# A change to a kernel

A Trainium2 kernel in Tile. Each change is traced through the code before it is run; then its result is given, and at the end why.

## The inputs

From the reference program:

~~~python
kernel_name = 'mk_xattn_seq_d2_seqx_r4_306c3e'
~~~

The reference program's inputs, by name, type and shape:

~~~text
x: float32 [128, 128, 256]
ctx_1024: float32 [128, 128, 256]
L0_xattn_ln1_g: float32 [256]
L0_xattn_ln1_b: float32 [256]
L0_xattn_sa_wq: float32 [256, 256]
L0_xattn_sa_bq: float32 [256]
L0_xattn_sa_wk: float32 [256, 256]
L0_xattn_sa_bk: float32 [256]
L0_xattn_sa_wv: float32 [256, 256]
L0_xattn_sa_bv: float32 [256]
L0_xattn_sa_wo: float32 [256, 256]
L0_xattn_sa_bo: float32 [256]
L0_xattn_ln2_g: float32 [256]
L0_xattn_ln2_b: float32 [256]
L0_xattn_ca_wq: float32 [256, 256]
L0_xattn_ca_bq: float32 [256]
L0_xattn_ca_wk: float32 [256, 256]
L0_xattn_ca_bk: float32 [256]
L0_xattn_ca_wv: float32 [256, 256]
L0_xattn_ca_bv: float32 [256]
L0_xattn_ca_wo: float32 [256, 256]
L0_xattn_ca_bo: float32 [256]
L0_xattn_ln3_g: float32 [256]
L0_xattn_ln3_b: float32 [256]
L0_xattn_fc1_w: float32 [256, 1024]
L0_xattn_fc1_b: float32 [1024]
L0_xattn_fc2_w: float32 [1024, 256]
L0_xattn_fc2_b: float32 [256]
L1_xattn_trans_W: float32 [512, 256]
L1_xattn_trans_b: float32 [256]
~~~

## The kernel

This version passes the check below. Lines that stand in the diff are not repeated here, as marked.

~~~python
from contextlib import ExitStack
import numpy as np
import concourse.bass as bass
import concourse.tile as tile
from concourse import mybir
from concourse._compat import with_exitstack
F32 = mybir.dt.float32
F32R = mybir.dt.float32r
BF16 = mybir.dt.bfloat16
F16 = mybir.dt.float16
AF = mybir.ActivationFunctionType
ALU = mybir.AluOpType
AX = mybir.AxisListType
P = 128
E = 256
H = 16
HD = 16
FF = 1024
EPS = 1e-5
G = 2
# ... lines 21 to 26 stand in the diff
    x_d, c_d = a["x"], a["ctx_1024"]
    NB = x_d.shape[0]
# ... lines 29 to 34 stand in the diff
    nc.sync.dma_start(ident, a["ident"])
    ident16 = cp.tile([P, P], BF16, name="ident16")
    nc.vector.tensor_copy(ident16, ident)
    ctab = cp.tile([P, P], F32, name="ctab")
    stab = cp.tile([P, P], F32, name="stab")
    ntab = cp.tile([P, P], F32, name="ntab")
    nc.sync.dma_start(ctab, a["rope_cos"])
    nc.sync.dma_start(stab, a["rope_sin"])
    nc.vector.tensor_scalar(ntab, stab, -1.0, None, ALU.mult)
    mhalf = cp.tile([P, G], F32, name="mhalf")
# ... lines 45 to 56 stand in the diff
        return t
# ... lines 58 to 185 stand in the diff
            nc.vector.bn_aggr(mv[:, b], st[:, b])
        nc.gpsimd.tensor_scalar(rs, mv[:, :, 1], EPS, None, ALU.add)
        nc.gpsimd.tensor_tensor(rs, rs, mhalf, ALU.pow)
        for b in range(G):
            nc.vector.tensor_scalar(xn[:, b], t[:, b], mv[:, b, 0:1], rs[:, b : b + 1], ALU.subtract, ALU.mult)
# ... lines 191 to 207 stand in the diff
            nc.vector.scalar_tensor_tensor(t1[:, m].rearrange("p (g t) -> p g t", g=G), src, bm, bc(ctab), ALU.add, ALU.mult)
            nc.vector.scalar_tensor_tensor(
# ... lines 210 to 309 stand in the diff
                [(aT[0][:, k, b * P : (b + 1) * P], aT[1][:, k, b * P : (b + 1) * P]) for k in range(2)],
# ... lines 311 to 348 stand in the diff
                    pf[:, m2, :],
# ... lines 350 to 395 stand in the diff
                po[:, b, :],
                [(x3T[0][:, k, bs], x3T[1][:, k, bs]) for k in range(2)] + [(tT[0][:, k, bs], tT[1][:, k, bs]) for k in range(2)],
# ... lines 398 to 409 stand in the diff
    "ln3_g", "ln3_b", "fc1_w", "fc1_b", "fc2_w", "fc2_b", "W", "b",
]
def _full(name):
    if name in ("x", "ctx_1024"):
        return name
    if name in ("W", "b"):
        return f"L1_xattn_trans_{name}"
    return f"L0_xattn_{name}"
def _constants():
    inv = (1.0 / 10000.0 ** (np.arange(0, HD, 2, dtype=np.float32) / np.float32(HD))).astype(np.float32)
    f = np.outer(np.arange(P, dtype=np.float32), inv).astype(np.float32)
    cos = np.repeat(np.cos(f).T.astype(np.float32), H, axis=0)
    sin = np.repeat(np.sin(f).T.astype(np.float32), H, axis=0)
    return {
        "ident": np.eye(P, dtype=np.float32),
        "rope_cos": np.ascontiguousarray(cos),
        "rope_sin": np.ascontiguousarray(sin),
    }
def kernel(**inputs):
    import concourse.bacc as _bacc
    from concourse.bass_utils import run_bass_kernel_spmd as _run
    nc = _bacc.Bacc("TRN2", target_bir_lowering=False, num_devices=1)
    arrays, args = {}, {}
    data = {n: np.ascontiguousarray(inputs[_full(n)]) for n in _INS}
    data.update(_constants())
    for name, arr in data.items():
        arrays[f"in_{name}_dram"] = arr
# ... lines 437 to 443 stand in the diff
~~~

## The check

Each version is built for the chip and then run in the instruction-level simulator with its race detector on. The run must end, and the outputs must be finite and agree with the reference within bounds. A version can fail by a data race, a semaphore race, a deadlock, NaN or inf, wrong values, a read of memory that it has not written, or a refusal by the build. The simulator fills memory that was never written with NaN and refuses most reads of bytes that still belong to an earlier tile. Tile gives a tile its slot at its first write; tiles of one tag take their slots in the order in which the code first writes them, while other ready work may be reordered; a deadlock over slots is found when the kernel is built.

## Change 1, to the kernel above

~~~diff
--- before.py
+++ after.py
@@ -21,6 +21,14 @@
 T = G * P
 NV = 49
 BIG = -1.0e30
+PB = {"s1": 1, "s2": 1, "av": 1, "pA": 1, "pC": 1, "pE": 2, "pF": 1}
+PTAG = {"A": "pA", "C": "pC", "E": "pE", "G": "pF", "F": "pF"}
+NBUF = {
+    "fA": 1, "fC": 2, "fE": 1, "fF": 2, "xnA": 1, "xnC": 1, "xnE": 1, "th": 1, "at0": 1, "at1": 1,
+    "t1A": 1, "t2A": 1, "t1C": 1, "t2C": 1, "partsA": 1, "partsC": 1,
+    "p": 3, "ph": 3, "pl": 3, "g": 2, "xt": 5, "ctC": 1, "ctF": 1, "st": 3, "v": 6,
+}
+SP = {"c": (0.0, 0.5), "f": (0.0, 0.5), "e": (0.5, 1.0), "a": (0.5, 1.0)}
 @with_exitstack
 def xattn_kernel(ctx: ExitStack, tc: tile.TileContext, a: dict, out: bass.AP):
     nc = tc.nc
@@ -29,6 +37,7 @@
     NG = NB // G
     cp = ctx.enter_context(tc.tile_pool(name="cp", bufs=1))
     wk = ctx.enter_context(tc.tile_pool(name="wk", bufs=2))
+    sp = ctx.enter_context(tc.tile_pool(name="sp", bufs=3))
     dr = ctx.enter_context(tc.tile_pool(name="dr", bufs=3, space=bass.MemoryType.DRAM))
     ps = ctx.enter_context(tc.tile_pool(name="ps", bufs=2, space=bass.MemoryType.PSUM))
     ident = cp.tile([P, P], F32, name="ident")
@@ -45,12 +54,14 @@
     nc.vector.memset(mhalf, -0.5)
     ones3 = cp.tile([3, P], BF16, name="ones3")
     nc.vector.memset(ones3, 1.0)
-    zero = cp.tile([P, 4, P], BF16, name="zero")
+    zero = wk.tile([P, P], BF16, name="zero", tag="ph", bufs=NBUF["ph"])
     nc.vector.memset(zero, 0.0)
-    mask_qk = cp.tile([P, 4, P], BF16, name="mask_qk")
-    mask_kq = cp.tile([P, 4, P], BF16, name="mask_kq")
-    nc.gpsimd.affine_select(mask_qk, zero, [[0, 4], [-1, P]], ALU.is_ge, BIG, base=0, channel_multiplier=1)
-    nc.gpsimd.affine_select(mask_kq, zero, [[0, 4], [1, P]], ALU.is_ge, BIG, base=0, channel_multiplier=-1)
+    mask_qk = cp.tile([P, P], BF16, name="mask_qk")
+    mask_kq = cp.tile([P, P], BF16, name="mask_kq")
+    nc.gpsimd.affine_select(mask_qk, zero, [[-1, P]], ALU.is_ge, BIG, base=0, channel_multiplier=1)
+    nc.gpsimd.affine_select(mask_kq, zero, [[1, P]], ALU.is_ge, BIG, base=0, channel_multiplier=-1)
+    mask_qk4 = mask_qk.rearrange("p (o t) -> p o t", o=1).broadcast_to((P, 4, P))
+    mask_kq4 = mask_kq.rearrange("p (o t) -> p o t", o=1).broadcast_to((P, 4, P))
     def col(name, src, n):
         t = cp.tile([P, n], F32, name=name)
         nc.sync.dma_start(t, src.rearrange("(k p) -> p k", p=P), allow_slow_non_contiguous=True)
@@ -58,128 +69,134 @@
     g1, b1 = col("g1", a["ln1_g"], 2), col("b1", a["ln1_b"], 2)
     g2, b2 = col("g2", a["ln2_g"], 2), col("b2", a["ln2_b"], 2)
     g3, b3 = col("g3", a["ln3_g"], 2), col("b3", a["ln3_b"], 2)
-    def load_w(src, k, n):
-        w = wk.tile([P, k, n], F32, name="wraw", tag="gh", bufs=1)
-        nc.sync.dma_start(w, src.rearrange("(k p) n -> p k n", p=P))
-        return w
-    def permuted(w):
-        wp = wk.tile([P, 2, E], F32, name="wp", tag="fl", bufs=3)
-        for k in range(2):
-            for m in range(2):
-                nc.vector.tensor_copy(
-                    wp[:, k, m * P : (m + 1) * P].rearrange("p (i h) -> p i h", i=8),
-                    w[:, k, :].rearrange("p (h m i) -> p m i h", h=H, m=2)[:, m],
-                )
-        return wp
-    def split_w(name, w, k, n, g=None, scale=None):
-        hi = cp.tile([P, k, n], F32R, name=f"{name}_h")
-        lo = cp.tile([P, k, n], F32R, name=f"{name}_l")
-        sc = w
-        if g is not None or scale is not None:
-            sc = wk.tile([P, k, n], F32, name="wsc", tag="gl", bufs=1)
-            for i in range(k):
-                nc.vector.tensor_scalar(
-                    sc[:, i], w[:, i], 1.0 if g is None else g[:, i : i + 1], scale or 1.0, ALU.mult, ALU.mult
-                )
-        nc.scalar.copy(hi, sc)
-        nc.vector.tensor_tensor(lo, sc, hi.bitcast(F32), ALU.subtract)
-        return hi, lo
-    def bias_cols(name, src_ap, w, n, lnb, scale, perm):
-        nt = n // P
-        bt = cp.tile([P, nt], F32, name=f"{name}_b")
-        if perm:
-            v = src_ap.rearrange("(h m i o) -> m i h o", h=H, m=2, o=1)
-            for m in range(2):
-                for i in range(8):
-                    nc.sync.dma_start(bt[i * 16 : (i + 1) * 16, m : m + 1], v[m, i], allow_slow_non_contiguous=True)
-        else:
-            nc.sync.dma_start(bt, src_ap.rearrange("(k p) -> p k", p=P), allow_slow_non_contiguous=True)
-        if lnb is not None:
-            acc = ps.tile([P, 512], F32, name="mm")
-            for m in range(nt):
-                for k in range(2):
-                    lhsT = w[:, k, m * P : (m + 1) * P]
-                    nc.tensor.matmul(acc[:, m : m + 1], lhsT, lnb[:, k : k + 1], start=(k == 0), stop=(k == 1))
-            nc.vector.tensor_tensor(bt, bt, acc[:, :nt], ALU.add)
-        if scale is not None:
-            nc.vector.tensor_scalar(bt, bt, scale, None, ALU.mult)
-        return bt
     def row_parts(name, src_row):
         n = src_row.shape[-1]
         parts = cp.tile([3, n], BF16, name=f"{name}_p")
         r = src_row
         for i in range(3):
-            p = wk.tile([1, n], BF16, name=f"{name}_p{i}", tag="ph")
+            p = wk.tile([1, n], BF16, name=f"{name}_p{i}", tag="ph", bufs=NBUF["ph"])
             nc.vector.tensor_copy(p, r)
             nc.sync.dma_start(parts[i : i + 1, :], p)
             if i < 2:
-                r2 = wk.tile([1, n], F32, name=f"{name}_r{i}", tag="tm", bufs=3)
+                r2 = wk.tile([1, n], F32, name=f"{name}_r{i}", tag="pl", bufs=NBUF["pl"])
                 nc.vector.tensor_tensor(r2, r, p, ALU.subtract)
                 r = r2
         return parts
     def row(name, src):
-        t = wk.tile([1, src.shape[0]], F32, name=name, tag="xt")
+        t = wk.tile([1, src.shape[0]], F32, name=name, tag="xt", bufs=NBUF["xt"])
         nc.sync.dma_start(t, src.rearrange("(o n) -> o n", o=1))
         return t
+    def sb(tag, shape, dtype, name):
+        return wk.tile(shape, dtype, name=name, tag=tag, bufs=NBUF[tag])
+    def pb(sg, shape, dtype=F32, name="mm"):
+        tag = PTAG.get(sg, sg)
+        return ps.tile(shape, dtype, name=name, tag=tag, bufs=PB[tag])
     W, B = {}, {}
-    for pre, g, b in (("sa", g1, b1), ("ca", g2, b2)):
-        for n in "qkv":
-            ln = pre == "sa" or n == "q"
-            w = load_w(a[f"{pre}_w{n}"], 2, E)
-            qk = n != "v"
-            scale = HD ** -0.5 if n == "q" else None
-            if qk:
-                w = permuted(w)
-            W[pre + n] = split_w(pre + n, w, 2, E, g if ln else None, scale)
-            B[pre + n] = bias_cols(pre + n, a[f"{pre}_b{n}"], w, E, b if ln else None, scale, qk)
-        w = load_w(a[f"{pre}_wo"], 2, E)
-        W[pre + "o"] = split_w(pre + "o", w, 2, E)
-        acc = ps.tile([P, 512], F32, name="mm")
-        for k in range(2):
-            nc.tensor.matmul(acc[:1, :E], B[pre + "v"][:, k : k + 1], w[:, k, :], start=(k == 0), stop=(k == 1))
-        bo = row(pre + "bo", a[f"{pre}_bo"])
-        nc.vector.tensor_tensor(bo, bo, acc[:1, :E], ALU.add)
-        B[pre + "o"] = row_parts(pre + "bo", bo)
-    w = load_w(a["fc1_w"], 2, FF)
-    W["f1"] = split_w("f1", w, 2, FF, g3)
-    B["f1"] = bias_cols("f1", a["fc1_b"], w, FF, b3, None, False)
-    w = load_w(a["fc2_w"], 8, E)
-    W["f2"] = split_w("f2", w, 8, E)
+    def prepare(name, src, kt, n, g=None, perm=False, scale=None, bias=None, lnb=None, row_bias=None):
+        hi = cp.tile([P, kt, n], F32R, name=f"{name}_h")
+        lo = cp.tile([P, kt, n], F32R, name=f"{name}_l")
+        nt = n // P
+        if bias is not None and row_bias is None:
+            bt = cp.tile([P, nt], F32, name=f"{name}_b")
+            if perm:
+                v = bias.rearrange("(h m i o) -> m i h o", h=H, m=2, o=1)
+                for m in range(2):
+                    for i in range(8):
+                        nc.sync.dma_start(bt[i * 16 : (i + 1) * 16, m : m + 1], v[m, i], allow_slow_non_contiguous=True)
+            else:
+                nc.sync.dma_start(bt, bias.rearrange("(k p) -> p k", p=P), allow_slow_non_contiguous=True)
+        acc = None
+        if lnb is not None or row_bias is not None:
+            acc = pb("E", [P, 512])
+        cw = min(n, 512)
+        for k in range(kt):
+            for c in range(0, n, cw):
+                raw = wk.tile([P, cw], F32, name="raw", tag="p", bufs=NBUF["p"])
+                nc.sync.dma_start(raw, src[k * P : (k + 1) * P, c : c + cw])
+                if perm:
+                    wp = wk.tile([P, cw], F32, name="wp", tag="t2C", bufs=NBUF["t2C"])
+                    for m in range(2):
+                        nc.vector.tensor_copy(
+                            wp[:, m * P : (m + 1) * P].rearrange("p (i h) -> p i h", i=8),
+                            raw.rearrange("p (h m i) -> p m i h", h=H, m=2)[:, m],
+                        )
+                    raw = wp
+                if lnb is not None:
+                    for m in range(cw // P):
+                        mc = k * nt + c // P + m
+                        nc.tensor.matmul(
+                            acc[:, mc : mc + 1], raw[:, m * P : (m + 1) * P], lnb[:, k : k + 1],
+                            start=True, stop=True,
+                        )
+                if row_bias is not None:
+                    nc.tensor.matmul(acc[:1, :n], row_bias[:, k : k + 1], raw, start=(k == 0), stop=(k == kt - 1))
+                sc = raw
+                if g is not None or scale is not None:
+                    sc = wk.tile([P, cw], F32, name="wsc", tag="gh", bufs=NBUF["g"])
+                    nc.vector.tensor_scalar(
+                        sc, raw, 1.0 if g is None else g[:, k : k + 1], scale or 1.0, ALU.mult, ALU.mult
+                    )
+                nc.scalar.copy(hi[:, k, c : c + cw], sc)
+                nc.vector.tensor_tensor(lo[:, k, c : c + cw], sc, hi[:, k, c : c + cw].bitcast(F32), ALU.subtract)
+        W[name] = (hi, lo)
+        if row_bias is not None:
+            r = row(name + "_r", bias)
+            nc.vector.tensor_tensor(r, r, acc[:1, :n], ALU.add)
+            B[name] = row_parts(name, r)
+        elif bias is not None:
+            if lnb is not None:
+                for k in range(kt):
+                    nc.vector.tensor_tensor(bt, bt, acc[:, k * nt : (k + 1) * nt], ALU.add)
+            if scale is not None:
+                nc.vector.tensor_scalar(bt, bt, scale, None, ALU.mult)
+            B[name] = bt
+    QS = HD ** -0.5
+    prepare("saq", a["sa_wq"], 2, E, g1, True, QS, a["sa_bq"], b1)
+    prepare("sak", a["sa_wk"], 2, E, g1, True, None, a["sa_bk"], b1)
+    prepare("sav", a["sa_wv"], 2, E, g1, False, None, a["sa_bv"], b1)
+    prepare("cak", a["ca_wk"], 2, E, None, True, None, a["ca_bk"])
+    prepare("cav", a["ca_wv"], 2, E, None, False, None, a["ca_bv"])
+    prepare("sao", a["sa_wo"], 2, E, bias=a["sa_bo"], row_bias=B["sav"])
+    prepare("caq", a["ca_wq"], 2, E, g2, True, QS, a["ca_bq"], b2)
+    prepare("cao", a["ca_wo"], 2, E, bias=a["ca_bo"], row_bias=B["cav"])
+    prepare("f1", a["fc1_w"], 2, FF, g3, False, None, a["fc1_b"], b3)
+    prepare("f2", a["fc2_w"], 8, E)
     B["f2"] = row_parts("f2b", row("f2r", a["fc2_b"]))
-    w = load_w(a["W"], 4, E)
-    W["t"] = split_w("t", w, 4, E)
+    prepare("t", a["W"], 4, E)
     B["t"] = row_parts("tb", row("tr", a["b"]))
-    NST = 2
-    qst = [cp.tile([98, H, T], BF16, name=f"qst{i}") for i in range(NST)]
-    kst = [cp.tile([98, H, T], BF16, name=f"kst{i}") for i in range(NST)]
-    vst = [cp.tile([P, G, H, NV], BF16, name=f"vst{i}") for i in range(NST)]
+    NST, NVT = NBUF["st"], NBUF["v"]
+    qst = [cp.tile([98, H, P], BF16, name=f"qst{i}") for i in range(NST)]
+    kst = [cp.tile([98, H, P], BF16, name=f"kst{i}") for i in range(NST)]
+    vst = [cp.tile([P, H, NV], BF16, name=f"vst{i}") for i in range(NVT)]
     for i in range(NST):
         nc.gpsimd.memset(kst[i][96:98], -1.0)
-        nc.gpsimd.memset(vst[i][:, :, :, 48:49], 1.0)
+    for i in range(NVT):
+        nc.gpsimd.memset(vst[i][:, :, 48:49], 1.0)
     def mm3(o, lh, rh, first=True, last=True):
         seq = []
         for (xh, xl), (yh, yl) in zip(lh, rh):
             seq += [(xh, yh), (xh, yl), (xl, yh)]
         for i, (x, y) in enumerate(seq):
-            nc.tensor.matmul(o, x, y, start=first and i == 0, stop=last and i == len(seq) - 1)
-    def split_T(name, psum, n):
-        tg, nb = ("c", 2) if name == "cT" else ("f", 3)
-        hi = wk.tile([P, 2, n], F32R, name=f"{name}h", tag=f"{tg}h", bufs=nb)
-        lo = wk.tile([P, 2, n], F32R, name=f"{name}l", tag=f"{tg}l", bufs=nb)
+            nc.tensor.matmul(
+                o, x, y, start=first and i == 0, stop=last and i == len(seq) - 1, skip_group_check=not first
+            )
+    def split_T(sg, name, psum, n):
+        hi = wk.tile([P, 2, n], F32R, name=f"{name}h", tag=f"fh{sg}", bufs=NBUF[f"f{sg}"])
+        lo = wk.tile([P, 2, n], F32R, name=f"{name}l", tag=f"fl{sg}", bufs=NBUF[f"f{sg}"])
         nc.scalar.copy(hi, psum)
         nc.vector.tensor_tensor(lo, psum, hi.bitcast(F32), ALU.subtract)
         return hi, lo
-    def to_fm(name, t):
-        pt = ps.tile([P, 2, T], F32, name="tr", bufs=1)
+    def to_fm(sg, name, t):
+        pt = pb(sg, [P, 2, T], name="tr")
         for b in range(G):
             for k in range(2):
                 nc.tensor.transpose(pt[:, k, b * P : (b + 1) * P], t[:, b, k * P : (k + 1) * P], ident)
-        return split_T(name, pt, T)
-    def layernorm(t):
-        st = wk.tile([P, G, 6], F32, name="st")
-        mv = wk.tile([P, G, 2], F32, name="mv")
-        rs = wk.tile([P, G], F32, name="rs")
-        xn = wk.tile([P, G, E], F32, name="xn", tag="tm", bufs=3)
+        return split_T(sg, name, pt, T)
+    def layernorm(sg, t):
+        st = sp.tile([P, G, 6], F32, name="st", tag=f"st{sg}", bufs=2)
+        mv = sp.tile([P, G, 2], F32, name="mv", tag=f"mv{sg}", bufs=2)
+        rs = sp.tile([P, G], F32, name="rs", tag=f"rs{sg}", bufs=2)
+        xn = sb(f"xn{sg}", [P, G, E], F32, "xn")
         for b in range(G):
             nc.vector.bn_stats(st[:, b], t[:, b])
         for b in range(G):
@@ -191,17 +208,17 @@
         return xn
     def bc(tab):
         return tab.rearrange("p (o t) -> p o t", o=1).broadcast_to((P, G, P))
-    def project_qk(xT, w, bias, st, which):
+    def project_qk(sg, xT, w, bias, which):
         wh, wl = w
-        pq = ps.tile([P, 2, T], F32, name="mm")
+        pq = pb(sg, [P, 2, T])
         for m in range(2):
             mm3(
                 pq[:, m, :],
                 [(wh[:, k, m * P : (m + 1) * P], wl[:, k, m * P : (m + 1) * P]) for k in range(2)],
                 [(xT[0][:, k, :], xT[1][:, k, :]) for k in range(2)],
             )
-        t1 = wk.tile([P, 2, T], F32, name="t1")
-        t2 = wk.tile([P, 2, T], F32, name="t2")
+        t1 = sb(f"t1{sg}", [P, 2, T], F32, "t1")
+        t2 = sb(f"t2{sg}", [P, 2, T], F32, "t2")
         for m in range(2):
             src = pq[:, m, :].rearrange("p (g t) -> p g t", g=G)
             bm = bias[:, m : m + 1]
@@ -210,100 +227,107 @@
                 t2[:, 1 - m].rearrange("p (g t) -> p g t", g=G), src, bm, bc(stab if m == 0 else ntab), ALU.add, ALU.mult
             )
         nc.gpsimd.tensor_tensor(t1, t1, t2, ALU.add)
-        parts = wk.tile([P, 3, 2, T], BF16, name="parts", bufs=1)
+        parts = sb(f"parts{sg}", [P, 3, 2, T], BF16, "parts")
         nc.scalar.copy(parts[:, 0], t1)
         nc.gpsimd.tensor_tensor(t2, t1, parts[:, 0], ALU.subtract)
         nc.scalar.copy(parts[:, 1], t2)
         nc.gpsimd.tensor_tensor(parts[:, 2], t2, parts[:, 1], ALU.subtract)
-        d = dr.tile([48, H, T], BF16, name="qkd")
+        d = dr.tile([48, H, T], BF16, name=f"d{which}{sg}", bufs=3)
         nc.sync.dma_start(
             d.rearrange("(s i) h t -> (i h) s t", i=8),
             parts.rearrange("p s m t -> p (s m) t"),
         )
-        dv = d.rearrange("r h t -> r (h t)")
-        sv = st.rearrange("r h t -> r (h t)")
-        if which == "q":
-            nc.sync.dma_start(sv[0:48], dv)
-            nc.sync.dma_start(sv[48:80], dv[0:32])
-            nc.sync.dma_start(sv[80:96], dv[0:16])
-        else:
-            d3 = dv.rearrange("(o r) x -> o r x", o=1)
-            nc.sync.dma_start(sv[0:48], d3[:, 0:16].broadcast_to((3, 16, H * T)))
-            nc.sync.dma_start(sv[48:80], d3[:, 16:32].broadcast_to((2, 16, H * T)))
-            nc.sync.dma_start(sv[80:96], dv[32:48])
-    def project_v(xT, w, v):
-        pv = ps.tile([P, G, E], F32, name="mm")
+        return d
+    def restack(n, b, dq, dk):
+        q, k = qst[n % NST], kst[n % NST]
+        bs = slice(b * P, (b + 1) * P)
+        nc.sync.dma_start(q[0:48], dq[:, :, bs])
+        nc.sync.dma_start(q[48:80], dq[0:32, :, bs])
+        nc.sync.dma_start(q[80:96], dq[0:16, :, bs])
+        for lo, hi, src, rpt in ((0, 48, 0, 3), (48, 80, 16, 2), (80, 96, 32, 1)):
+            for i in range(rpt):
+                nc.sync.dma_start(k[lo + i * 16 : lo + i * 16 + 16], dk[src : src + 16, :, bs])
+    def project_v(sg, xT, w, n):
+        pv = pb(sg, [P, G, E])
         for b in range(G):
             mm3(
                 pv[:, b, :],
                 [(xT[0][:, k, b * P : (b + 1) * P], xT[1][:, k, b * P : (b + 1) * P]) for k in range(2)],
                 [(w[0][:, k, :], w[1][:, k, :]) for k in range(2)],
             )
-        pvh = pv.rearrange("p g (h d) -> p (g h) d", h=H)
-        vv = v.rearrange("p g h n -> p (g h) n")
-        r = wk.tile([P, G * H, HD], F32, name="vr", tag="t2")
-        nc.scalar.copy(vv[:, :, 0:16], pvh)
-        nc.vector.tensor_tensor(r, pvh, vv[:, :, 0:16], ALU.subtract)
-        nc.scalar.copy(vv[:, :, 16:32], r)
-        nc.gpsimd.tensor_tensor(vv[:, :, 32:48], r, vv[:, :, 16:32], ALU.subtract)
-    def attention(b, q, k, v, causal, at):
-        bs = slice(b * P, (b + 1) * P)
-        mx = wk.tile([P, H], F32, name="mx")
+        pvh = pv.rearrange("p g (h d) -> p g h d", h=H)
+        r = sb(f"t2{sg}", [P, G, H, HD], F32, "vr")
+        for b in range(G):
+            v = vst[(n + b) % NVT]
+            nc.scalar.copy(v[:, :, 0:16], pvh[:, b])
+            nc.vector.tensor_tensor(r[:, b], pvh[:, b], v[:, :, 0:16], ALU.subtract)
+            nc.scalar.copy(v[:, :, 16:32], r[:, b])
+            nc.gpsimd.tensor_tensor(v[:, :, 32:48], r[:, b], v[:, :, 16:32], ALU.subtract)
+    def pass1(n, causal):
+        q, k = qst[n % NST], kst[n % NST]
+        mx = sp.tile([P, H], F32, name="mx")
         for hg in range(4):
-            s1 = ps.tile([P, 4, P], F32, name="s1", bufs=1)
+            s1 = pb("s1", [P, 4, P], name="s1")
             if causal:
-                nc.tensor.matmul(s1, ident16, mask_qk, start=True, stop=False, skip_group_check=True)
+                nc.tensor.matmul(s1, ident16, mask_qk4, start=True, stop=False, skip_group_check=True)
             for j in range(4):
                 h = hg * 4 + j
                 nc.tensor.matmul(
-                    s1[:, j], q[0:96, h, bs], k[0:96, h, bs], start=not causal, stop=True, skip_group_check=True
+                    s1[:, j], q[0:96, h], k[0:96, h], start=not causal, stop=True, skip_group_check=True
                 )
             nc.vector.tensor_reduce(mx[:, hg * 4 : hg * 4 + 4], s1, AX.X, ALU.max)
-        mp = wk.tile([P, 2, H], BF16, name="mp")
-        nc.vector.tensor_copy(mp[:, 0], mx)
-        nc.vector.tensor_tensor(mp[:, 1], mx, mp[:, 0], ALU.subtract)
-        pm = ps.tile([2 * H, P], BF16, name="tr", bufs=1)
-        nc.tensor.transpose(pm, mp.rearrange("p s h -> p (s h)"), ident16)
-        mt = wk.tile([2 * H, P], BF16, name="mt")
-        nc.scalar.copy(mt, pm)
-        for s in range(2):
-            nc.sync.dma_start(q[96 + s : 97 + s, :, bs], mt[s * H : (s + 1) * H, :])
-        for half in range(2):
-            av = ps.tile([P, 8, 64], F32, name="av", bufs=1)
-            for hq in range(2):
-                hg = half * 2 + hq
-                s2 = ps.tile([P, 4, P], F32, name="s2", bufs=2)
-                if causal:
-                    nc.tensor.matmul(s2, ident16, mask_kq, start=True, stop=False, skip_group_check=True)
-                for j in range(4):
-                    h = hg * 4 + j
-                    nc.tensor.matmul(s2[:, j], k[:, h, bs], q[:, h, bs], start=not causal, stop=True, skip_group_check=True)
-                p = wk.tile([P, 4, P], F32, name="p")
-                nc.scalar.activation(p, s2, AF.Exp)
-                ph = wk.tile([P, 4, P], F16, name="ph")
-                pl = wk.tile([P, 4, P], F16, name="pl")
-                nc.vector.tensor_copy(ph, p)
-                nc.gpsimd.tensor_tensor(pl, p, ph, ALU.subtract)
-                for j in range(4):
-                    h = hg * 4 + j
-                    o = av[:, hq * 4 + j, :NV]
-                    nc.tensor.matmul(o, ph[:, j], v[:, b, h, :], start=True, stop=False, skip_group_check=True)
-                    nc.tensor.matmul(o, pl[:, j], v[:, b, h, :], start=False, stop=True, skip_group_check=True)
-            rc = wk.tile([P, 8, 1], F32, name="rc")
-            sm = wk.tile([P, 8, HD], F32, name="sm")
-            nc.vector.reciprocal(rc, av[:, :, 48:49])
-            nc.vector.tensor_reduce(sm, av[:, :, 0:48].rearrange("p h (s d) -> p h d s", s=3), AX.X, ALU.add)
-            nc.vector.tensor_tensor(
-                at[:, b, half * 128 : half * 128 + 128].rearrange("p (h d) -> p h d", h=8),
-                sm,
-                rc.broadcast_to((P, 8, HD)),
-                ALU.mult,
-            )
+            if hg == 3:
+                mp = sp.tile([P, 2, H], BF16, name="mp")
+                nc.vector.tensor_copy(mp[:, 0], mx)
+                nc.vector.tensor_tensor(mp[:, 1], mx, mp[:, 0], ALU.subtract)
+                pm = pb("s1", [2 * H, P], BF16, "pm")
+                nc.tensor.transpose(pm, mp.rearrange("p s h -> p (s h)"), ident16)
+                mt = sp.tile([2 * H, P], BF16, name="mt")
+                nc.scalar.copy(mt, pm)
+                for s in range(2):
+                    nc.sync.dma_start(q[96 + s : 97 + s], mt[s * H : (s + 1) * H, :])
+            yield
+    def pass2(n, causal, at):
+        q, k, v = qst[n % NST], kst[n % NST], vst[n % NVT]
+        av = None
+        for hg in range(4):
+            half, hq = hg // 2, hg % 2
+            if hq == 0:
+                av = ps.tile([P, 8, 64], F32, name="av", bufs=PB["av"])
+            s2 = pb("s2", [P, 4, P], name="s2")
+            if causal:
+                nc.tensor.matmul(s2, ident16, mask_kq4, start=True, stop=False, skip_group_check=True)
+            for j in range(4):
+                h = hg * 4 + j
+                nc.tensor.matmul(s2[:, j], k[:, h], q[:, h], start=not causal, stop=True, skip_group_check=True)
+            p = wk.tile([P, 4, P], F32, name="p", bufs=NBUF["p"])
+            nc.scalar.activation(p, s2, AF.Exp)
+            ph = wk.tile([P, 4, P], F16, name="ph", bufs=NBUF["ph"])
+            pl = wk.tile([P, 4, P], F16, name="pl", bufs=NBUF["pl"])
+            nc.scalar.activation(ph, s2, AF.Exp)
+            nc.gpsimd.tensor_tensor(pl, p, ph, ALU.subtract)
+            for j in range(4):
+                h = hg * 4 + j
+                o = av[:, hq * 4 + j, :NV]
+                nc.tensor.matmul(o, ph[:, j], v[:, h], start=True, stop=False, skip_group_check=True)
+                nc.tensor.matmul(o, pl[:, j], v[:, h], start=False, stop=True, skip_group_check=True)
+            if hq == 1:
+                rc = sp.tile([P, 8, 1], F32, name="rc")
+                sm = wk.tile([P, 8, HD], F32, name="sm", bufs=3)
+                nc.vector.reciprocal(rc, av[:, :, 48:49])
+                nc.vector.tensor_reduce(sm, av[:, :, 0:48].rearrange("p h (s d) -> p h d s", s=3), AX.X, ALU.add)
+                nc.vector.tensor_tensor(
+                    at[:, half * 128 : half * 128 + 128].rearrange("p (h d) -> p h d", h=8),
+                    sm,
+                    rc.broadcast_to((P, 8, HD)),
+                    ALU.mult,
+                )
+            yield
     def tm_out(o, lhs, rhs, bias):
         mm3(o, lhs, rhs, True, False)
         nc.tensor.matmul(o, ones3, bias, start=False, stop=True)
-    def add_out(xin, aT, w, bias, name):
-        po = ps.tile([P, G, E], F32, name="mm")
+    def add_out(sg, x, aT, w, bias):
+        po = pb(sg, [P, G, E])
         for b in range(G):
             tm_out(
                 po[:, b, :],
@@ -311,38 +335,53 @@
                 [(w[0][:, k, :], w[1][:, k, :]) for k in range(2)],
                 bias,
             )
-        xo = wk.tile([P, G, E], F32, name=name, bufs=2 if name == "x1" else 1)
-        nc.vector.tensor_tensor(xo, po, xin, ALU.add)
-        return xo
-    def group(g):
-        sl = slice(g * G, (g + 1) * G)
-        xt = wk.tile([P, G, E], F32, name="xt")
-        ct = wk.tile([P, G, E], F32, name="ct")
-        nc.sync.dma_start(xt, x_d[sl].rearrange("g p e -> p g e"))
-        nc.sync.dma_start(ct, c_d[sl].rearrange("g p e -> p g e"))
-        xT = to_fm("xT", layernorm(xt))
-        project_qk(xT, W["saq"], B["saq"], qst[0], "q")
-        project_qk(xT, W["sak"], B["sak"], kst[0], "k")
-        project_v(xT, W["sav"], vst[0])
-        cT = to_fm("cT", ct)
-        project_qk(cT, W["cak"], B["cak"], kst[1], "k")
-        project_v(cT, W["cav"], vst[1])
-        at = wk.tile([P, G, E], F32, name="at", tag="tm", bufs=3)
-        for b in range(G):
-            attention(b, qst[0], kst[0], vst[0], True, at)
-        x1 = add_out(xt, to_fm("aT", at), W["sao"], B["sao"], "x1")
-        xT = to_fm("xT", layernorm(x1))
-        project_qk(xT, W["caq"], B["caq"], qst[1], "q")
-        at = wk.tile([P, G, E], F32, name="at", tag="tm", bufs=3)
-        for b in range(G):
-            attention(b, qst[1], kst[1], vst[1], False, at)
-        x2 = add_out(x1, to_fm("aT", at), W["cao"], B["cao"], "x2")
-        xT = to_fm("xT", layernorm(x2))
-        gh = wk.tile([P, 8, T], F32R, name="gh", bufs=1)
-        gl = wk.tile([P, 8, T], F32R, name="gl", bufs=1)
+        nc.vector.tensor_tensor(x, po, x, ALU.add)
+    S = {}
+    def load_x(g):
+        t = wk.tile([P, G, E], F32, name="xt", bufs=NBUF["xt"])
+        nc.sync.dma_start(t, x_d[g * G : (g + 1) * G].rearrange("g p e -> p g e"))
+        S["x", g] = t
+    def load_c(sg, g):
+        t = sb(f"ct{sg}", [P, G, E], F32, "ct")
+        nc.sync.dma_start(t, c_d[g * G : (g + 1) * G].rearrange("g p e -> p g e"))
+        return t
+    def unit_of(g, c):
+        return 4 * g + 2 if c == 0 else 4 * (g + 2)
+    def stage_a(g):
+        xT = to_fm("A", "xT", layernorm("A", S["x", g]))
+        yield 0.5
+        dq = project_qk("A", xT, W["saq"], B["saq"], "q")
+        yield 1.3
+        dk = project_qk("A", xT, W["sak"], B["sak"], "k")
+        S["qk", g, 0] = dq, dk
+        yield 1.3
+        project_v("A", xT, W["sav"], unit_of(g, 0))
+        yield 1.3
+    def stage_c(g):
+        ct = load_c("C", g)
+        x = S["x", g]
+        add_out("C", x, to_fm("C", "aT", S.pop(("at", g, 0))), W["sao"], B["sao"])
+        yield 1.8
+        cT = to_fm("C", "cT", ct)
+        yield 0.5
+        dk = project_qk("C", cT, W["cak"], B["cak"], "k")
+        yield 1.3
+        xT = to_fm("C", "xT", layernorm("C", x))
+        yield 0.5
+        project_v("C", cT, W["cav"], unit_of(g, 1))
+        yield 1.3
+        dq = project_qk("C", xT, W["caq"], B["caq"], "q")
+        S["qk", g, 1] = dq, dk
+        yield 1.3
+    def stage_e(g):
+        x = S["x", g]
+        add_out("E", x, to_fm("E", "aT", S.pop(("at", g, 1))), W["cao"], B["cao"])
+        yield 1.8
+        xT = to_fm("E", "xT", layernorm("E", x))
+        yield 0.5
+        ga = wk.tile([P, 8, T], F32, name="ga", bufs=1)
         for mp in range(4):
-            pf = ps.tile([P, 2, T], F32, name="mm")
-            ga = wk.tile([P, 2, T], F32, name="ga")
+            pf = pb("E", [P, 2, T])
             for m2 in range(2):
                 m = mp * 2 + m2
                 mm3(
@@ -350,46 +389,62 @@
                     [(W["f1"][0][:, k, m * P : (m + 1) * P], W["f1"][1][:, k, m * P : (m + 1) * P]) for k in range(2)],
                     [(xT[0][:, k, :], xT[1][:, k, :]) for k in range(2)],
                 )
-                nc.scalar.activation(ga[:, m2], pf[:, m2, :], AF.Gelu_apprx_tanh, bias=B["f1"][:, m : m + 1])
-            ms = slice(mp * 2, mp * 2 + 2)
-            nc.vector.tensor_copy(gh[:, ms], ga)
-            nc.gpsimd.tensor_tensor(gl[:, ms], ga, gh[:, ms].bitcast(F32), ALU.subtract)
-        po = ps.tile([P, G, E], F32, name="mm")
-        for b in range(G):
-            tm_out(
-                po[:, b, :],
-                [(gh[:, k, b * P : (b + 1) * P], gl[:, k, b * P : (b + 1) * P]) for k in range(8)],
-                [(W["f2"][0][:, k, :], W["f2"][1][:, k, :]) for k in range(8)],
-                B["f2"],
-            )
-        x3 = wk.tile([P, G, E], F32, name="x3")
-        nc.vector.tensor_tensor(x3, po, x2, ALU.add)
-        x3T = to_fm("x3T", x3)
-        sc = ps.tile([P, G, P], F32, name="mm")
+                nc.scalar.activation(ga[:, m], pf[:, m2, :], AF.Identity, bias=B["f1"][:, m : m + 1])
+            yield 1.3
+        nc.scalar.activation(ga, ga, AF.Gelu_apprx_tanh)
+        S["ga", g] = ga
+    def stage_e2(g):
+        ga, x = S.pop(("ga", g)), S["x", g]
+        po = pb("G", [P, G, E])
+        bias = B["f2"].rearrange("p (o e) -> p o e", o=1).broadcast_to((3, G, E))
+        nc.tensor.matmul(po, ones3, bias, start=True, stop=False, skip_group_check=True)
+        for mp in range(4):
+            gh = wk.tile([P, 2, T], F32R, name="gh", bufs=NBUF["g"])
+            gl = wk.tile([P, 2, T], F32R, name="gl", bufs=NBUF["g"])
+            gm = ga[:, mp * 2 : mp * 2 + 2]
+            nc.vector.tensor_copy(gh, gm)
+            nc.gpsimd.tensor_tensor(gl, gm, gh.bitcast(F32), ALU.subtract)
+            for b in range(G):
+                bs = slice(b * P, (b + 1) * P)
+                for k2 in range(2):
+                    k = mp * 2 + k2
+                    mm3(po[:, b, :], [(gh[:, k2, bs], gl[:, k2, bs])], [(W["f2"][0][:, k, :], W["f2"][1][:, k, :])], False, b == G - 1 and k == 7)
+            yield 1.3
+        nc.vector.tensor_tensor(x, po, x, ALU.add)
+        yield 0.2
+    def stage_f(g):
+        ct, x3 = load_c("F", g), S.pop(("x", g))
+        cT = to_fm("F", "cT", ct)
+        x3T = to_fm("F", "x3T", x3)
+        yield 1.0
+        sc = pb("F", [P, G, P], name="sc")
         for b in range(G):
             bs = slice(b * P, (b + 1) * P)
             mm3(sc[:, b], [(x3T[0][:, k, bs], x3T[1][:, k, bs]) for k in range(2)], [(cT[0][:, k, bs], cT[1][:, k, bs]) for k in range(2)])
-        nm = wk.tile([P, G], F32, name="nm")
+        nm = sp.tile([P, G], F32, name="nm")
         nc.vector.tensor_reduce(nm, sc, AX.X, ALU.max, negate=True)
-        p1 = wk.tile([P, G, P], F32, name="p1", bufs=1)
-        su = wk.tile([P, G], F32, name="su")
+        p1 = wk.tile([P, G, P], F32, name="p1", tag="th", bufs=NBUF["th"])
+        su = sp.tile([P, G], F32, name="su")
         for b in range(G):
             nc.scalar.activation(p1[:, b], sc[:, b], AF.Exp, bias=nm[:, b : b + 1], accum_out=su[:, b : b + 1])
-        ru = wk.tile([P, G], F32, name="ru")
+        ru = sp.tile([P, G], F32, name="ru")
         nc.vector.reciprocal(ru, su)
         for b in range(G):
             nc.vector.tensor_scalar(p1[:, b], p1[:, b], ru[:, b : b + 1], None, ALU.mult)
-        pt = ps.tile([P, G, P], F32, name="tr", bufs=1)
+        yield 1.3
+        pt = pb("F", [P, G, P], name="pt")
         for b in range(G):
             nc.tensor.transpose(pt[:, b], p1[:, b], ident)
         pT = wk.tile([P, G, P], F32, name="pT", bufs=1)
         nc.scalar.copy(pT, pt)
-        ti = ps.tile([P, 2, T], F32, name="mm")
+        yield 0.2
+        ti = pb("F", [P, 2, T], name="ti")
         for b in range(G):
             for k in range(2):
                 nc.tensor.matmul(ti[:, k, b * P : (b + 1) * P], ct[:, b, k * P : (k + 1) * P], pT[:, b], start=True, stop=True)
-        tT = split_T("tT", ti, T)
-        po = ps.tile([P, G, E], F32, name="mm")
+        tT = split_T("F", "tT", ti, T)
+        yield 0.9
+        po = pb("F", [P, G, E])
         for b in range(G):
             bs = slice(b * P, (b + 1) * P)
             tm_out(
@@ -398,12 +453,83 @@
                 [(W["t"][0][:, k, :], W["t"][1][:, k, :]) for k in range(4)],
                 B["t"],
             )
-        th = wk.tile([P, G, E], F32, name="th", tag="tm", bufs=3)
+        th = sb("th", [P, G, E], F32, "th")
         nc.scalar.activation(th, po, AF.Tanh)
         nc.gpsimd.tensor_tensor(th, th, x3, ALU.add)
-        nc.sync.dma_start(out[sl].rearrange("g p e -> p g e"), th)
-    for g in range(NG):
-        group(g)
+        nc.sync.dma_start(out[g * G : (g + 1) * G].rearrange("g p e -> p g e"), th)
+        yield 2.7
+    def stream(items):
+        for st, g in items:
+            if 0 <= g < NG:
+                yield from st(g)
+    class Thread:
+        def __init__(self, start, end, items):
+            self.gen = stream(items)
+            self.start, self.end = start, end
+            self.total = sum(COST[st.__name__] for st, g in items if 0 <= g < NG)
+            self.done = 0.0
+        def run(self, t):
+            frac = min(1.0, max(0.0, (t - self.start) / (self.end - self.start)))
+            while self.done < frac * self.total - 1e-6 and self.pull():
+                pass
+            while frac >= 1.0 and self.pull():
+                pass
+        def pull(self):
+            c = next(self.gen, None)
+            if c is None:
+                return False
+            self.done += c
+            return True
+    COST = {"stage_a": 4.4, "stage_e2": 5.4, "stage_f": 6.1, "stage_c": 6.7, "stage_e": 7.5}
+    def unit(n):
+        s, u = divmod(n, 4)
+        return (s - 2, 1, u) if u < 2 else (s, 0, u - 2)
+    def live(n):
+        return n >= 0 and 0 <= unit(n)[0] < NG
+    load_x(0)
+    for _ in stage_a(0):
+        pass
+    stacked = 0
+    for s in range(NG + 3):
+        if s + 1 < NG:
+            load_x(s + 1)
+        threads = [
+            Thread(*SP["c"], [(stage_c, s - 1)]),
+            Thread(*SP["f"], [(stage_e2, s - 3), (stage_f, s - 3)]),
+            Thread(*SP["e"], [(stage_e, s - 2)]),
+            Thread(*SP["a"], [(stage_a, s + 1)]),
+        ]
+        for u in range(4):
+            n = 4 * s + u
+            g1 = g2 = iter(())
+            for i in range(5):
+                while stacked < n + NST:
+                    if live(stacked):
+                        g, c, b = unit(stacked)
+                        if ("qk", g, c) not in S:
+                            break
+                        restack(stacked, b, *S["qk", g, c])
+                    stacked += 1
+                if i == 4:
+                    break
+                if i == 0:
+                    if live(n):
+                        g, c, b = unit(n)
+                        if b == 0:
+                            S["at", g, c] = sb(f"at{c}", [P, G, E], F32, "at")
+                        g2 = pass2(n, c == 0, S["at", g, c][:, b])
+                    if live(n + 1):
+                        assert stacked > n + 1
+                        g1 = pass1(n + 1, unit(n + 1)[1] == 0)
+                next(g2, None)
+                if i < 2:
+                    next(g1, None)
+                    next(g1, None)
+                for t in threads:
+                    t.run((u * 4 + i + 1) / 16)
+            for it in (g1, g2):
+                for _ in it:
+                    pass
 _INS = [
     "x", "ctx_1024", "ln1_g", "ln1_b", "sa_wq", "sa_bq", "sa_wk", "sa_bk", "sa_wv", "sa_bv", "sa_wo", "sa_bo",
     "ln2_g", "ln2_b", "ca_wq", "ca_bq", "ca_wk", "ca_bk", "ca_wv", "ca_bv", "ca_wo", "ca_bo",
@@ -437,7 +563,7 @@
         args[name] = nc.dram_tensor(f"in_{name}_dram", arr.shape, mybir.dt.from_np(arr.dtype), kind="ExternalInput").ap()
     shape = data["x"].shape
     o = nc.dram_tensor("out_0_dram", shape, F32, kind="ExternalOutput").ap()
-    with tile.TileContext(nc) as tc:
+    with tile.TileContext(nc, schedule_with_timeline_sim=True) as tc:
         xattn_kernel(tc, args, o)
     r = _run(nc, [arrays], core_ids=[0])
     return r.results[0]["out_0_dram"]
~~~

### Trace

1. Hunks in order.
- Constants: PSUM tag counts `PB`, SBUF tag counts `NBUF`, thread windows `SP`.
- New SBUF pool `sp`.
- `zero` moves to tag "ph"; masks shrink to [P,P] and are read through step-0 views.
- Weight setup becomes `prepare`; `qst`/`kst` become 3 per-batch buffers, `vst` 6; `mm3` gains `skip_group_check`; helpers take a stage tag.
- `project_qk` returns DRAM tile `d`; new `restack`; `attention` splits into `pass1`/`pass2`; `ph` comes from a second Exp.
- `add_out` works in place; stages a, c, e.
- Gelu applied once over `ga`; `stage_e2` seeds `po` by a bias matmul; `stage_f` reloads the context.
- Software-pipelined driver.
- `schedule_with_timeline_sim=True`.

2. PSUM. s1 1 + s2 1 + av 1 + pA 1 + pC 1 + pE 2 + pF 1 = 8 banks. Each tile is at most 2 KiB per partition ([P,2,256] fp32, [P,8,64] fp32). Eight exist, so it fits exactly.

3. SBUF per partition, in KiB.
- cp: weights 8×4 + f1 16 + f2 16 + t 8 = 72; qst+kst 6×4 = 24; vst 6×1568 B = 9.19; tables 2.25; masks 0.5; ones3 0.25; four row parts 2; small columns about 0.5. Sum about 110.7.
- wk: fh/fl (1+2+1+2)×2×2 = 24; xn 6; th 2; at 4; t1/t2 8; parts 6; p 6; ph 3; pl 3; gh/gl 8 (`wsc` [P,512] fp32 is also 2); xt 10; ct 4; sm 1.5; ga 8; pT 1. Sum 94.5.
- sp: mt 0.75, mp, mx, nine layernorm tags and four small tags, about 2.
In bytes: cp 73728+24576+9408+2304+512+256+2048+about 500 = 113,330; wk 96,768; sp about 2,100; total about 212,200. The Trainium skill, "SBUF — State Buffer", gives about 208 KiB usable. The margin is under 1 KiB and depends on padding of the small tiles, which the printed lines do not fix.

4. Does `prepare` accumulate soundly? The `lnb` matmuls write column `k*nt + c//P + m` with `start=True, stop=True`; for f1 these are columns 0..15, each once, and both k halves are added to `bt`. Clearing bits leaves data intact. The `row_bias` group writes `acc[:1,:256]` over k=0,1 alone in its bank. Tag "pl": r0 and r1 live together, 3 slots. `B["sav"]` exists before "sao". Closed.

5. `stage_e2` accumulation. `matmul(po, ones3, bias, start=True)` writes all 512 columns and sets every bit. All later `mm3(..., False, ...)` add. The Trainium skill, "PSUM — Partial Sum Buffer", says a start clears only its own bank, and `po` holds pF alone until `tensor_tensor(x, po, x)`. `stage_f` follows it in the same thread, so pF passes cT, x3T, sc, pt, ti, po in order; each is copied out before the next. `tT` takes cT's fF slot after `sc`, cT's last reader. The sums are complete.

6. Unit map. `unit_of(g,0)=4g+2`, `unit_of(g,1)=4g+8`, matching `unit`. Units 0,1,4,5 are dead; 2,3 self g0; 6,7 self g1; 8,9 cross g0. At s=0,u=0: `stacked<3` restacks unit 2. u=1 restacks 3 and runs pass1(2). u=2 runs pass2(2). At s=1,u=1: `pass1(6)` needs stacked>6; `S["qk",1,0]` was set in s=0. At s=1,u=3, pass1(8) needs `S["qk",0,1]`: stage_c(0) finishes at t=0.5, the end of u=1. Unit 4s+6 needs stage_a(s+1): at s, u=3 the loop wants stacked<4s+6, so not yet. The last live unit 4NG+5 runs at s=NG+1; stage_e(NG-1) at s=NG+1, e2/f at s=NG+2, inside `range(NG+3)`. No assert fires.

7. Are qst/kst overwritten early? At unit n the loop restacks up to n+2 into slot (n+2)%3, last used by n-1, whose pass2 was drained by `for it in (g1, g2)`. Slots n and n+1 are distinct. Rows 96:98 of q are written in pass1(n) before pass2(n); k rows 96:98 by the memset. `restack` k layout: rows 0:48 three copies of 0:16, 48:80 two of 16:32, 80:96 of 32:48, equal to the old broadcast.

8. vst ring of 6. stage_a(s+1) writes units 4s+6, 4s+7 at the end of step s (project_v emitted once done reaches 3.1 of 4.4 and frac passes 0.70, t=14/16, during u=3). These slots held 4s and 4s+1, finished in u=0,1. stage_c(s-1) writes 4s+4, 4s+5 during u=1; slots held 4s-2, 4s-1, finished in step s-1. Units 4s+2, 4s+3 lie in other slots. Every read sees its own v.

9. Slot lifetimes.
- xt (5): x(g) loaded at s=g-1, last read in stage_f at s=g+3. At step s, x(s-3)..x(s+1) are five; x(s-4) ended in s-1.
- at0 (1): at(g,0) first written at s=g,u=2; stage_c(g) transposes it at the start of s=g+1; the next one is written at u=2. 
- at1 (1): written at s=g+2, u=0,1; stage_e(g) reads at u=2; the next at s+1,u=0.
- ga (1): stage_e(s-2) writes in the second half; stage_e2(s-3) read the previous one in the first half.
- fC (2): aT, cT, then xT takes aT's slot, freed by `add_out`; cT is read later by project_v in its own slot.
- t2C: `t2` is released before `vr`; `vr` before the q `t2`.
- DRAM dqA/dkA/dqC/dkC: restacked within two steps.
- th (1): `p1` is read by transposes before `th` is written.
Each wait points to work written earlier, so no cycle forms.

10. Race in stage_c: `add_out` updates `x` in place before `layernorm("C", x)`; stage_a(g) read it in step g-1. All accesses go through tracked tiles.

11. New operands. `activation(ph, s2, Exp)` reads PSUM, writes fp16 SBUF, right after the `p` Exp on ScalarE; scores have the max subtracted, so values are near 1 or below, and `pl = p - ph` still closes the split. GpSimd operands `p`, `ph`, `gm`, `r` are SBUF. Step-0 moving operands `mask_qk4` and `bias` present 512 columns, one bank; the Trainium skill does not say whether TensorE accepts a zero step. `pm` bf16 transpose into s1 has even unit-step runs. Identity with bias followed by in-place Gelu computes the same value. `pass1` with hg==3 requests `pm` on s1 after the reduce of the last `s1`, already emitted.

12. Weighing. No ordering, ring or accumulation fault was found. Remaining risks are build refusals: SBUF within about 1 KiB of the limit first, the zero-step matmul operands second. The riskiest new access is `project_v("A", ...)` reusing vst slots of units 4s, 4s+1; the window `"a": (0.5, 1.0)` closes it. The version is expected to pass, with SBUF exhaustion the likeliest alternative.

Verdict before the run: it passes the check (chance of passing: 62 in 100).

### Result

The version passed the check.

## Why change 1 passed

A near version deadlocked:

~~~text
DeadlockException: Deadlock detected!
Tile s1_646 (needed by I-647, InstMatmult from kernel.py::272) is waiting for a slot of tag 's1' (without tag= or offset=, a tile's tag is its name) of pool 'ps' (bufs=1); all of that tag's slots are held by s1_639.
Tile s2_761 (needed by I-762, InstMatmult from kernel.py::299) is waiting for a slot of tag 's2' (without tag= or offset=, a tile's tag is its name) of pool 'ps' (bufs=1); all of that tag's slots are held by s2_678.
Tile sao_r1_287 (needed by I-288, InstTensorTensor from kernel.py::82) is waiting for a slot of tag 'xnA' of pool 'wk' (bufs=1); all of that tag's slots are held by sao_r0_282.
[cut]
~~~

From that version to this one:

~~~diff
--- before.py
+++ after.py
@@ -79,5 +79,5 @@
             nc.sync.dma_start(parts[i : i + 1, :], p)
             if i < 2:
-                r2 = wk.tile([1, n], F32, name=f"{name}_r{i}", tag="xnA", bufs=NBUF["xnA"])
+                r2 = wk.tile([1, n], F32, name=f"{name}_r{i}", tag="pl", bufs=NBUF["pl"])
                 nc.vector.tensor_tensor(r2, r, p, ALU.subtract)
                 r = r2
~~~

The slot dependency in setup that separates the two versions is the residual chain in `row_parts`. On trip i=1, `nc.vector.tensor_tensor(r2, r, p, ALU.subtract)` reads `r`, which is the `r2` of trip 0, and makes the first write to a new `r2` of the same tag. Two tiles of that tag must therefore hold slots during one instruction.

The deciding rule comes from the message and the code. A tile keeps its slot until its readers finish, so an instruction that reads one tile of a tag and first writes another needs at least two slots.

The near version used `tag="xnA"` with `NBUF["xnA"]` = 1. The message names this pair: `sao_r1_287`, needed by I-288 (InstTensorTensor), waits for the slot held by `sao_r0_282`, which that same instruction reads. "sao" is the first `prepare` call that reaches `row_parts`. The waits on `s1` and `s2` likely follow from this stall, though the message is cut and does not say so.

The passing line is `tag="pl", bufs=NBUF["pl"]`, with 3 slots for 2 live tiles. The [1, 256] fp32 row is 1 KiB, the same size as the [P, 4, P] fp16 `pl` tile, so the tag does not grow. The original kernel was protected by `tag="tm", bufs=3`.

The trace in hindsight. Step 4 decided the point that the near version broke: "Tag "pl": r0 and r1 live together, 3 slots". Step 12 named the `vst` reuse as the riskiest access instead; its timing (t=14/16, u=3) recounts correctly.

Step 3 rested on estimates for the small `cp` columns and the `sp` padding, while its 96,768 B for `wk` recounts exactly. Step 11 left the zero-step matmul operands open.

The pass settles that SBUF fits and that the build and simulator accept `mask_qk4`, `mask_kq4` and the broadcast `bias`. Their behaviour on a chip is not run.

To carry over. When a scratch tile is moved onto another tag to save SBUF, check whether one instruction reads an earlier tile of that tag while first writing the next, as in `r = r2` chains. Such a tag needs at least two slots.
